# A change to a kernel

A Trainium2 kernel in Tile for eight cores. Each change is traced through the code before it is run; then its result is given, and at the end why.

## The inputs

From the reference program:

~~~python
kernel_name = 'mk_seq_preln_d1_jaxref_r8_fae5c9'
_drawn_inputs = setup_float32
def setup_float32(seed: int=0):
    np.random.seed(seed)
    _w = jnp.asarray
    def _L0_attn_setup():
        import math
        import jax, jax.numpy as jnp
        import numpy as np
        B, T, D = (2, 256, 256)
        H = 16
        HD = D // H
        key = jax.random.key(0)
        k1, k2, k3 = jax.random.split(key, 3)
        x = jax.random.normal(k1, (B, T, D), dtype=jnp.float32)
        w_attn = jax.random.normal(k2, (D, 3 * D), dtype=jnp.float32) * (1.0 / math.sqrt(D))
        w_proj = jax.random.normal(k3, (D, D), dtype=jnp.float32) * (1.0 / math.sqrt(D))
        return {'x': x, 'w_attn': w_attn, 'w_proj': w_proj}
    _L0_attn_in = _L0_attn_setup()
    def _L0_ffn_setup():
        import jax, jax.numpy as jnp
        import numpy as np
        from jax import lax
        H = 256
        I = 128
        E = 32
        K = 4
        SH_I = 256
        EPS = 1e-06
        def _rmsnorm(x, w, eps=EPS):
            var = jnp.mean(jnp.square(x.astype(jnp.float32)), axis=-1, keepdims=True)
            return (x * lax.rsqrt(var + eps)).astype(x.dtype) * w
        key = jax.random.key(0)
        ks = jax.random.split(key, 8)
        s = lambda d: 1.0 / np.sqrt(d)
        return {'x': jax.random.normal(ks[0], (2, 256, H), jnp.float32), 'norm_w': jnp.ones((H,), jnp.float32), 'router_w': jax.random.normal(ks[1], (E, H), jnp.float32) * s(H), 'w1': jax.random.normal(ks[2], (E, H, 2 * I), jnp.float32) * s(H), 'w2': jax.random.normal(ks[3], (E, I, H), jnp.float32) * s(I), 'sg': jax.random.normal(ks[4], (H, SH_I), jnp.float32) * s(H), 'su': jax.random.normal(ks[5], (H, SH_I), jnp.float32) * s(H), 'sd': jax.random.normal(ks[6], (SH_I, H), jnp.float32) * s(SH_I)}
    _L0_ffn_in = _L0_ffn_setup()
    _d = {'L0_attn_x': _L0_attn_in['x'], 'L0_attn_w_attn': _L0_attn_in['w_attn'], 'L0_attn_w_proj': _L0_attn_in['w_proj'], 'L0_ffn_norm_w': _L0_ffn_in['norm_w'], 'L0_ffn_router_w': _L0_ffn_in['router_w'], 'L0_ffn_w1': _L0_ffn_in['w1'], 'L0_ffn_w2': _L0_ffn_in['w2'], 'L0_ffn_sg': _L0_ffn_in['sg'], 'L0_ffn_su': _L0_ffn_in['su'], 'L0_ffn_sd': _L0_ffn_in['sd']}
    _x0 = _d['L0_attn_x']
    _d['L0_attn_x'] = jax.random.normal(jax.random.fold_in(jax.random.key(0), 1), (1, 1024, 256), dtype=_x0.dtype)
    del _x0
    return _d
def setup_float32(seed=0):
    import zlib
    import numpy as np
    out = dict(_drawn_inputs(seed))
    spreads = {'L0_ffn_norm_w': (1.0, 0.2)}
    factors = {}
    for name, (base, spread) in spreads.items():
        noise = np.random.default_rng([zlib.crc32(name.encode()), seed]).standard_normal(out[name].shape)
        drawn = base * np.exp(spread * noise) if base else spread * noise
        out[name] = jnp.asarray(drawn.astype(out[name].dtype))
    for name, factor in factors.items():
        out[name] = (out[name] * factor).astype(out[name].dtype)
    return out
def setup_inputs():
    return {k: jnp.asarray(v).astype(jnp.bfloat16) for k, v in setup_float32(0).items()}
~~~

## The kernel

This version passes the check below.

~~~python
from concourse import mybir
import concourse.bass as bass
ACT = mybir.ActivationFunctionType
ALU = mybir.AluOpType
BF = mybir.dt.bfloat16
F32 = mybir.dt.float32
G8 = [list(range(8))]
E = 32
def input_shard_spec():
    return {"L0_attn_x": (None, ("core_a", "core_b", "hbm"), None)}
def kernel(tc, ins, outs):
    nc = tc.nc
    x, wat, wpr = ins["L0_attn_x"], ins["L0_attn_w_attn"], ins["L0_attn_w_proj"]
    out = outs[0]
    PE, DVE, POOL, SP = mybir.EngineType.PE, mybir.EngineType.DVE, mybir.EngineType.Pool, mybir.EngineType.SP
    ACTE = mybir.EngineType.Activation
    from contextlib import ExitStack
    with ExitStack() as es:
        cst = es.enter_context(tc.sbuf_pool(name="cst", bufs=1))
        wk = es.enter_context(tc.sbuf_pool(name="wk", bufs=1))
        rot = es.enter_context(tc.sbuf_pool(name="rot", bufs=3))
        pbig = es.enter_context(tc.psum_pool(name="pbig", bufs=2))
        pms = es.enter_context(tc.psum_pool(name="pms", bufs=1))
        pacc = es.enter_context(tc.psum_pool(name="pacc", bufs=1))
        es.enter_context(tc.manual_schedule(engines={PE, DVE, POOL, ACTE, SP}))
        xs = cst.tile([128, 256], BF, name="xs")
        nc.sync.dma_start(out=xs[:], in_=x[0])
        watt = cst.tile([128, 2, 768], BF, name="watt")
        nc.scalar.dma_start(out=watt[:], in_=wat[:, :].rearrange("(k p) c -> p k c", p=128))
        rws = cst.tile([E, 256], BF, name="rws")
        nc.sync.dma_start(out=rws[:], in_=ins["L0_ffn_router_w"][:, :])
        nw = cst.tile([128, 2], BF, name="nw")
        nc.sync.dma_start(out=nw[:], in_=ins["L0_ffn_norm_w"][:].rearrange("(k p) -> p k", p=128))
        wpro = cst.tile([128, 2, 256], BF, name="wpro")
        nc.sync.dma_start(out=wpro[:], in_=wpr[:, :].rearrange("(k p) c -> p k c", p=128))
        wd = []
        def wload(o, i, after=None):
            d = nc.sync.dma_start(out=o, in_=i)
            if after is None and len(wd) >= 11:
                after = wd[-4]
            if after is not None:
                tc.add_manual_dep(d.ins, after.ins.name, mybir.DependencyInfo(
                    mybir.DependencyClass.Sync, mybir.DependencyReason.DATA), reason="pace")
            wd.append(d)
        w1 = cst.tile([128, E + 2, 2, 256], BF, name="w1")
        w2 = cst.tile([128, E + 2, 256], BF, name="w2")
        sg = ins["L0_ffn_sg"][:, :].rearrange("(k p) (s c) -> p s k c", p=128, s=2)
        su = ins["L0_ffn_su"][:, :].rearrange("(k p) (s c) -> p s k c", p=128, s=2)
        for s in range(2):
            wload(w1[:, s, :, 0:128], sg[:, s])
            wload(w1[:, s, :, 128:256], su[:, s])
        w1v = ins["L0_ffn_w1"][:, :, :].rearrange("e (k p) c -> p e k c", p=128)
        w2v = ins["L0_ffn_w2"][:, :, :].rearrange("e p c -> p e c")
        wload(w1[:, 2:4], w1v[:, 0:2])
        wload(w2[:, 0:2, :], ins["L0_ffn_sd"][:, :].rearrange("(s p) c -> p s c", p=128))
        wload(w1[:, 4:6], w1v[:, 2:4])
        wsrc = cst.tile([128, 512], BF, name="wsrc")
        nc.vector.memset(wsrc[:], 0.0)
        wps = pacc.tile([128, 512], F32, name="wps", tag="macc")
        def warm_pe(n):
            for _ in range(n):
                nc.tensor.matmul(wps[:], wsrc[:, 0:128], wsrc[:], start=True, stop=True)
        warm_pe(8)
        ident = cst.tile([128, 128], BF, name="ident")
        nc.gpsimd.memset(ident[:], 0.0)
        nc.gpsimd.affine_select(out=ident[:], in_=ident[:], pattern=[[-1, 128]], compare_op=ALU.not_equal,
                                fill=1.0, base=0, channel_multiplier=1)
        mhalf = cst.tile([128, 1], F32, name="mhalf")
        nc.gpsimd.memset(mhalf[:], -0.5)
        cmask = cst.tile([128, 128], BF, name="cmask")
        nc.gpsimd.memset(cmask[:], 3e38)
        nc.gpsimd.affine_select(out=cmask[:], in_=cmask[:], pattern=[[1, 128]], compare_op=ALU.is_ge,
                                fill=0.0, base=0, channel_multiplier=-1)
        vaug = wk.tile([128, 8, 2, 17], BF, name="vaug")
        nc.vector.memset(vaug[:], 1.0)
        qka = wk.tile([64, 2, 8, 128], BF, name="qka")
        nc.vector.memset(qka[0:33, 1].bitcast(F32), 1.0019378662109375)
        nc.vector.memset(qka[0:33, 0], 0.0)
        warm = cst.tile([1, 1], F32, name="warm")
        nc.scalar.activation(warm[:], mhalf[0:1, :], ACT.Exp)
        def tile_on(sl, shape, dt, name):
            return wk.tile([128] + shape, dt, name=name)[sl]
        def ln_stats(src, sl, nm, mul=1.0, eps=1e-5):
            st = tile_on(sl, [6], F32, f"st{nm}")
            nc.vector.bn_stats(st, src)
            mv = tile_on(sl, [2], F32, f"mv{nm}")
            nc.vector.bn_aggr(mv, st)
            ve = tile_on(sl, [1], F32, f"ve{nm}")
            nc.vector.tensor_scalar(ve, mv[:, 1:2], mul, eps, ALU.mult, ALU.add)
            r = tile_on(sl, [1], F32, f"r{nm}")
            nc.gpsimd.tensor_tensor(r, ve, mhalf[sl, :], ALU.pow)
            return mv, r
        mv0, r0 = ln_stats(xs[:], slice(0, 128), "0")
        chunks = [(0, 4), (4, 8)]
        xrx = wk.tile([128, 256], BF, name="xrx")
        yr = [wk.tile([128, 2, 8, 16], BF, name=f"yr{ci}") for ci in range(2)]
        oc = [wk.tile([128, qb - qa, 256], BF, name=f"oc{ci}") for ci, (qa, qb) in enumerate(chunks)]
        cc = es.enter_context(tc.collective(
            replica_groups=G8, shared_outs=[qka[:], vaug[:], xrx[:]] + [t[:] for t in yr] + [t[:] for t in oc], sems=7))
        sqk, sv, sx, sy0, sy1, so0, so1 = cc.sems
        sy, so = (sy0, sy1), (so0, so1)
        inc = cc.remote_dma_broadcast_einops(xrx[:], xs[:], remote_sem=sx, rearrange="R (S i) d -> S (R i) d",
                                             sizes=dict(S=8))
        cc.wait_inc(sx, inc, acquire=[xrx[:]])
        xn = wk.tile([128, 256], BF, name="xn")
        nc.vector.tensor_scalar(xn[:], xs[:], mv0[:, 0:1], r0[:, 0:1], ALU.subtract, ALU.mult)
        xnT = wk.tile([128, 2, 128], BF, name="xnT")
        tp = pms.tile([128, 2, 128], BF, name="tp", tag="ms")
        for k in range(2):
            nc.tensor.transpose(tp[:, k, :], xn[:, k * 128:(k + 1) * 128], ident[:])
        nc.vector.tensor_copy(xnT[:], tp[:])
        qkp = [pbig.tile([128, 2, 128], F32, name=f"qkp{g}", tag="big") for g in range(2)]
        vp = pms.tile([128, 256], F32, name="vp", tag="gb")
        for g in range(2):
            for s in range(2):
                c0 = s * 256 + g * 128
                for k in range(2):
                    nc.tensor.matmul(qkp[g][:, s, :], watt[:, k, c0:c0 + 128], xnT[:, k, :], start=k == 0, stop=k == 1)
        for k in range(2):
            nc.tensor.matmul(vp[:], xnT[:, k, :], watt[:, k, 512:768], start=k == 0, stop=k == 1)
        qk = [wk.tile([128, 2, 128], BF, name=f"qk{g}") for g in range(2)]
        nc.vector.tensor_copy(qk[0][:], qkp[0][:])
        nc.scalar.copy(qk[1][:], qkp[1][:])
        vs = wk.tile([128, 256], BF, name="vs")
        evac = nc.vector.tensor_copy(vs[:], vp[:])
        wload(w2[:, 2:4], w2v[:, 0:2], after=evac)
        wload(w2[:, 4:6], w2v[:, 2:4])
        for b in range(4, E, 2):
            wload(w1[:, 2 + b:4 + b], w1v[:, b:b + 2])
            if b % 4 == 2:
                wload(w2[:, b:b + 4], w2v[:, b - 2:b + 2])
        inc = 0
        for g in range(2):
            inc += cc.remote_dma_broadcast_einops(qka[32 * g + 1:32 * g + 17], qk[g][:], remote_sem=sqk,
                                                  rearrange="R (S p) a t -> S p a R t")
        cc.wait_inc(sqk, inc, acquire=[qka[:]])
        inc = cc.remote_dma_broadcast_einops(vaug[:, :, :, 0:16], vs[:].rearrange("t (g s d) -> t g s d", g=2, s=8),
                                             remote_sem=sv, rearrange="R t g S d -> S t R g d")
        cc.wait_inc(sv, inc, acquire=[vaug[:]])
        rwT = cst.tile([128, 2, E], BF, name="rwT")
        tpr = pms.tile([128, 2, E], BF, name="tpr", tag="ms")
        for k in range(2):
            nc.tensor.transpose(tpr[:, k, :], rws[:, k * 128:(k + 1) * 128], ident[0:E, 0:E])
        nc.vector.tensor_copy(rwT[:], tpr[:])
        yps = {}
        def scores(ci, kb):
            qa, qb = chunks[ci]
            q0 = max(qa, kb)
            N = (qb - q0) * 128
            sp = pbig.tile([128, 2, 512], F32, name="sp", tag="big")
            for h in range(2):
                r = slice(32 * h, 32 * h + 17)
                nc.tensor.matmul(sp[:, h, 0:N], qka[r, 1, kb, :], qka[r, 0, q0:qb, :], start=True, stop=True)
            pt = rot.tile([128, 2, 512], BF, name="pt", tag="pt", bufs=4)
            nc.scalar.activation(pt[:, :, 0:N], sp[:, :, 0:N], ACT.Exp, scale=0.25)
            return pt
        def mask(ci, kb, pt):
            if kb >= chunks[ci][0]:
                nc.vector.tensor_tensor(pt[:, :, 0:128], pt[:, :, 0:128],
                                        cmask[:].unsqueeze(1).broadcast_to([128, 2, 128]), ALU.min)
        def values(ci, kb, pt):
            qa, qb = chunks[ci]
            q0 = max(qa, kb)
            if kb == 0:
                yps[ci] = pacc.tile([128, qb - qa, 2, 17], F32, name=f"yps{ci}", tag="yacc")
            for qt in range(q0, qb):
                for h in range(2):
                    nc.tensor.matmul(yps[ci][:, qt - qa, h, :], pt[:, h, (qt - q0) * 128:(qt - q0 + 1) * 128],
                                     vaug[:, kb, h, :], start=kb == 0 and qt == qa and h == 0, stop=kb == qt,
                                     skip_group_check=True)
        def yout(ci):
            qa, qb = chunks[ci]
            nq = qb - qa
            rec = wk.tile([128, nq, 2, 1], F32, name=f"rec{ci}")
            nc.vector.reciprocal(rec[:], yps[ci][:, :, :, 16:17])
            y = wk.tile([128, nq, 2, 16], BF, name=f"y{ci}")
            nc.vector.tensor_tensor(y[:], yps[ci][:, :, :, 0:16], rec[:].broadcast_to([128, nq, 2, 16]), ALU.mult)
            inc = 0
            for g in range(2):
                inc += cc.remote_dma_broadcast_einops(yr[ci][16 * qa:16 * qb, g], y[:, :, g, :], remote_sem=sy[ci],
                                                      rearrange="R (S i) q d -> S (q i) R d", sizes=dict(S=8))
            cc.wait_inc(sy[ci], inc, acquire=[yr[ci][:]])
        units = [(ci, kb) for ci, (qa, qb) in enumerate(chunks) for kb in range(qb)]
        st = [dict(), dict()]
        def pre(ci):
            c = st[ci]
            qa, qb = chunks[ci]
            T = (qb - qa) * 16
            sl = slice(16 * qa, 16 * qb)
            idt = ident[sl, sl]
            yT = wk.tile([128, 2, T], BF, name=f"yT{ci}")
            tp = pms.tile([128, 2, T], BF, name="tpy", tag="ms")
            for g in range(2):
                nc.tensor.transpose(tp[:, g, :], yr[ci][sl, g], idt)
            yield "T1"
            nc.vector.tensor_copy(yT[:], tp[:])
            yield "T1c"
            pp = pms.tile([128, 256], F32, name="pp", tag="ms")[sl]
            for g in range(2):
                nc.tensor.matmul(pp, yT[:, g, :], wpro[:, g, :], start=g == 0, stop=g == 1)
            x1 = tile_on(sl, [256], F32, f"x1{ci}")
            yield "T2"
            nc.vector.tensor_tensor(x1, pp, xrx[sl], ALU.add)
            s6 = tile_on(sl, [6], F32, f"s6{ci}")
            nc.vector.bn_stats(s6, x1)
            yield "x1"
            mv = tile_on(sl, [2], F32, f"mvc{ci}")
            nc.vector.bn_aggr(mv, s6)
            ve2 = tile_on(sl, [2], F32, f"ve2{ci}")
            r2 = tile_on(sl, [2], F32, f"r2{ci}")
            nc.vector.tensor_scalar(ve2[:, 0:1], mv[:, 1:2], 1.0 + 1e-6, 1e-11, ALU.mult, ALU.add)
            nc.gpsimd.tensor_tensor(r2[:, 0:1], ve2[:, 0:1], mhalf[sl, :], ALU.pow)
            nc.vector.tensor_scalar(ve2[:, 1:2], mv[:, 1:2], 1e-5, None, ALU.add)
            nc.gpsimd.tensor_tensor(r2[:, 1:2], ve2[:, 1:2], mhalf[sl, :], ALU.pow)
            yield "stats"
            h0 = tile_on(sl, [256], BF, f"h0{ci}")
            nc.vector.tensor_scalar(h0, x1, mv[:, 0:1], r2[:, 0:1], ALU.subtract, ALU.mult)
            yield "h0"
            tph = pms.tile([128, 2, T], BF, name="tph", tag="ms")
            for k in range(2):
                nc.tensor.transpose(tph[:, k, :], h0[:, k * 128:(k + 1) * 128], idt)
            yield "T3"
            hT = c["hT"] = wk.tile([128, 2, T], BF, name=f"hT{ci}")
            nc.vector.tensor_tensor(hT[:], tph[:], nw[:].unsqueeze(2).broadcast_to([128, 2, T]), ALU.mult)
            yield "hT"
            lp = pms.tile([128, E], F32, name="lp", tag="ms")[sl]
            for k in range(2):
                nc.tensor.matmul(lp, hT[:, k, :], rwT[:, k, :], start=k == 0, stop=k == 1)
            yield "router"
            top = tile_on(sl, [8], F32, f"top{ci}")
            nc.vector.max(top, lp)
            nm = tile_on(sl, [1], F32, f"nm{ci}")
            nc.vector.tensor_scalar(nm, top[:, 0:1], -1.0, None, ALU.mult)
            ex = tile_on(sl, [E], F32, f"ex{ci}")
            nc.scalar.activation(ex, lp, ACT.Exp, bias=nm[:, 0:1])
            yield "ex"
            gs = tile_on(sl, [1], F32, f"gs{ci}")
            gm = tile_on(sl, [E], F32, f"gm{ci}")
            nc.vector.scalar_tensor_tensor(gm, lp, top[:, 3:4], ex, ALU.is_ge, ALU.mult, accum_out=gs)
            gr = tile_on(sl, [1], F32, f"gr{ci}")
            nc.vector.reciprocal(gr, gs)
            gt = tile_on(sl, [E], BF, f"gt{ci}")
            nc.vector.tensor_scalar(gt, gm, gr[:, 0:1], 0.5, ALU.mult, ALU.mult)
            yield "gt"
            tg = pms.tile([E, T], BF, name="tg", tag="ms")
            nc.tensor.transpose(tg[:], gt, idt)
            yield "T5"
            gT = c["gT"] = wk.tile([E, T], BF, name=f"gT{ci}")
            nc.vector.tensor_copy(gT[:], tg[:])
            yield "gT"
            res = c["res"] = tile_on(sl, [256], F32, f"res{ci}")
            nc.gpsimd.tensor_scalar(res, x1, mv[:, 0:1], r2[:, 1:2], ALU.subtract, ALU.mult)
            nc.gpsimd.tensor_tensor(res, res, x1, ALU.add)
            yield "res"
        GE = 8
        groups = [(0, 2)] + [(e, min(GE, E + 2 - e)) for e in range(2, E + 2, GE)]
        bufs = {}
        def moe_up(g):
            ci, gi = seq[g]
            e, n = groups[gi]
            gu = pbig.tile([128, 2, GE, 64], F32, name="gu", tag="big")
            bufs[g] = dict(gu=gu)
            for s in range(2):
                for j in range(n):
                    for k in range(2):
                        nc.tensor.matmul(gu[:, s, j, :], w1[:, e + j, k, s * 128:(s + 1) * 128], st[ci]["hT"][:, k, :],
                                         start=k == 0, stop=k == 1)
        def moe_tanh(g):
            n, b = groups[seq[g][1]][1], bufs[g]
            b["th"] = rot.tile([128, GE, 64], BF, name="th", tag="th")
            nc.scalar.activation(b["th"][:, 0:n], b["gu"][:, 0, 0:n], ACT.Tanh, scale=0.5)
            b["u"] = rot.tile([128, GE, 64], BF, name="u", tag="u")
            nc.scalar.copy(b["u"][:, 0:n], b["gu"][:, 1, 0:n])
        def moe_silu(g):
            n, b = groups[seq[g][1]][1], bufs[g]
            b["a"] = rot.tile([128, GE, 64], BF, name="a", tag="a")
            nc.vector.scalar_tensor_tensor(b["a"][:, 0:n], b["th"][:, 0:n], 1.0, b["gu"][:, 0, 0:n], ALU.add, ALU.mult)
        def moe_gates(g):
            ci, gi = seq[g]
            e, n = groups[gi]
            b = bufs[g]
            gb = b["gb"] = pms.tile([128, GE, 64], F32, name="gb", tag="gb")
            for j in range(n):
                nc.tensor.matmul(gb[:, j, :], ident[0:E, e - 2 + j:e - 1 + j].broadcast_to([E, 128]), st[ci]["gT"][:],
                                 start=True, stop=True)
        def moe_gcopy(g):
            n, b = groups[seq[g][1]][1], bufs[g]
            b["gbs"] = rot.tile([128, GE, 64], BF, name="gbs", tag="gbs")
            nc.scalar.copy(b["gbs"][:, 0:n], b["gb"][:, 0:n])
        def moe_mul(g):
            gi = seq[g][1]
            n, b = groups[gi][1], bufs[g]
            a, u = b["a"][:, 0:n], b["u"][:, 0:n]
            if gi == 0:
                nc.vector.scalar_tensor_tensor(a, a, 0.5, u, ALU.mult, ALU.mult)
            else:
                nc.vector.tensor_tensor(a, a, u, ALU.mult)
                nc.vector.tensor_tensor(a, a, b["gbs"][:, 0:n], ALU.mult)
        def moe_down(g):
            ci, gi = seq[g]
            a = bufs[g]["a"]
            c = st[ci]
            e, n = groups[gi]
            if gi == 0:
                c["yacc"] = pacc.tile([128, 2, 64], F32, name=f"yacc{ci}", tag="macc")
            for j in range(n):
                for d in range(2):
                    nc.tensor.matmul(c["yacc"][:, d, :], w2[:, e + j, d * 128:(d + 1) * 128], a[:, j, :],
                                     start=e + j == 0 and d == 0, stop=e + j == E + 1, skip_group_check=True)
        def fin(ci):
            c = st[ci]
            qa, qb = chunks[ci]
            nq = qb - qa
            T = nq * 16
            sl = slice(16 * qa, 16 * qb)
            yT2 = wk.tile([128, 2, T], BF, name=f"yT2{ci}")
            nc.vector.tensor_copy(yT2[:], c["yacc"][:])
            tpo = pms.tile([128, 256], BF, name="tpo", tag="ms")[sl]
            for d in range(2):
                nc.tensor.transpose(tpo[:, d * 128:(d + 1) * 128], yT2[:, d, :], ident[:])
            o = tile_on(sl, [256], BF, f"o{ci}")
            nc.vector.tensor_tensor(o, tpo, c["res"], ALU.add)
            inc = cc.remote_dma_broadcast_einops(oc[ci][:], o, remote_sem=so[ci],
                                                 repeat="R (q i) d -> S (R i) q d", sizes=dict(q=nq))
            cc.wait_inc(so[ci], inc, acquire=[oc[ci][:]])
            nc.sync.dma_start(out=out[0, qa * 128:qb * 128, :].rearrange("(q p) d -> p q d", p=128), in_=oc[ci][:])
        ng = len(groups)
        seq = [(ci, gi) for ci in range(2) for gi in range(ng)]
        moe_ops = dict(u=moe_up, t=moe_tanh, s=moe_silu, g=moe_gates, c=moe_gcopy, m=moe_mul, d=moe_down)
        pts = {}
        preA = pre(0)
        preB = pre(1)
        def run(words):
            for w in words.split():
                if w[0] in "SMV" and w[1] in "AB" and w[2:].isdigit():
                    u = ("AB".index(w[1]), int(w[2:]))
                    if w[0] == "S":
                        pts[u] = scores(*u)
                    elif w[0] == "M":
                        mask(*u, pts[u])
                    else:
                        values(*u, pts.pop(u))
                elif w == "yA":
                    yout(0)
                elif w == "yB":
                    yout(1)
                elif w[:2] in ("a:", "b:"):
                    got = next(preA if w[0] == "a" else preB)
                    assert got == w[2:], (got, w)
                elif w[:2] == "fi":
                    fin("AB".index(w[3]))
                elif w[:1] in moe_ops and w[1:].isdigit():
                    moe_ops[w[:1]](int(w[1:]))
                else:
                    assert w[:4] == "warm", w
                    warm_pe(int(w[4:]))
        run("""SA0 SA1 MA0 MA1 SA2 VA0 MA2 SA3 VA1 MA3 SB0 VA2 VA3 yA SB1 SB2 VB0 SB3 VB1 a:T1 a:T1c SB4 a:T2 VB2 a:x1
               SB5 VB3 a:stats MB4 SB6 VB4 MB5 SB7 VB5 MB6 VB6 a:h0 a:T3 MB7 a:hT VB7 a:router u0 yB a:ex t0 u1 t1
               s0 a:gt m0 a:T5 a:gT g1 c1 s1 a:res m1 u2 t2 s2 b:T1 b:T1c d0 g2 c2 m2 b:T2 b:x1
               u3 t3 d1 s3 b:stats g3 c3 m3 b:h0 u4 t4 d2 b:T3 b:hT s4 g4 c4 b:router b:ex m4 b:gt
               d3 u5 t5 s5 m5 b:T5 b:gT u6 t6 s6 d4 finA g6 c6 m6 b:res
               u7 t7 s7 d5 g7 c7 m7 u8 t8 s8 d6 g8 c8 m8 u9 t9 s9 d7 g9 c9 m9 d8 d9
               finB""")
~~~

## The check

Each version is built for the chip and then run in the instruction-level simulator with its race detector on. The run must end, and the outputs must be finite and agree with the reference within bounds. A version can fail by a data race, a semaphore race, a deadlock, NaN or inf, wrong values, a read of memory that it has not written, or a refusal by the build. The simulator fills memory that was never written with NaN and refuses most reads of bytes that still belong to an earlier tile. Tile gives a tile its slot at its first write; tiles of one tag take their slots in the order in which the code first writes them, while other ready work may be reordered; a deadlock over slots is found when the kernel is built. The race detector takes semaphore waits and drains, with what follows from them, as order. Queue order serves between TensorE's matmuls and transposes, except in the row-tile case below; on another engine it does not order a compute instruction's write after an earlier compute instruction's read, whatever the distance. It also counts as data races, when nothing orders them, two engines on one PSUM bank and 32-partition quadrant, reads included; two matmuls from different row tiles of one tiling mode into one bank and quadrant; and two Pool instructions in which different Q7 cores both read or both write the same 16 partitions, the cores being counted from each operand's start partition. A wait on an engine's compute instruction covers its earlier compute instructions. Most reads of SBUF or PSUM bytes last written under another tensor's name are refused, padding included.

## Change 1, to the kernel above

~~~diff
--- before.py
+++ after.py
@@ -71,6 +71,12 @@
         nc.gpsimd.memset(cmask[:], 3e38)
         nc.gpsimd.affine_select(out=cmask[:], in_=cmask[:], pattern=[[1, 128]], compare_op=ALU.is_ge,
                                 fill=0.0, base=0, channel_multiplier=-1)
+        hsel = cst.tile([128, 8], BF, name="hsel")
+        nc.gpsimd.memset(hsel[:], 1.0)
+        nc.gpsimd.affine_select(out=hsel[:], in_=hsel[:], pattern=[[-16, 8]], compare_op=ALU.is_ge,
+                                fill=0.0, base=0, channel_multiplier=1)
+        nc.gpsimd.affine_select(out=hsel[:], in_=hsel[:], pattern=[[16, 8]], compare_op=ALU.is_ge,
+                                fill=0.0, base=15, channel_multiplier=-1)
         vaug = wk.tile([128, 8, 2, 17], BF, name="vaug")
         nc.vector.memset(vaug[:], 1.0)
         qka = wk.tile([64, 2, 8, 128], BF, name="qka")
@@ -93,11 +99,12 @@
         mv0, r0 = ln_stats(xs[:], slice(0, 128), "0")
         chunks = [(0, 4), (4, 8)]
         xrx = wk.tile([128, 256], BF, name="xrx")
+        nrx = wk.tile([128, 8], BF, name="nrx")
         yr = [wk.tile([128, 2, 8, 16], BF, name=f"yr{ci}") for ci in range(2)]
         oc = [wk.tile([128, qb - qa, 256], BF, name=f"oc{ci}") for ci, (qa, qb) in enumerate(chunks)]
         cc = es.enter_context(tc.collective(
-            replica_groups=G8, shared_outs=[qka[:], vaug[:], xrx[:]] + [t[:] for t in yr] + [t[:] for t in oc], sems=7))
-        sqk, sv, sx, sy0, sy1, so0, so1 = cc.sems
+            replica_groups=G8, shared_outs=[qka[:], vaug[:], xrx[:], nrx[:]] + [t[:] for t in yr] + [t[:] for t in oc], sems=8))
+        sqk, sv, sx, sy0, sy1, so0, so1, sf = cc.sems
         sy, so = (sy0, sy1), (so0, so1)
         inc = cc.remote_dma_broadcast_einops(xrx[:], xs[:], remote_sem=sx, rearrange="R (S i) d -> S (R i) d",
                                              sizes=dict(S=8))
@@ -137,49 +144,128 @@
         inc = cc.remote_dma_broadcast_einops(vaug[:, :, :, 0:16], vs[:].rearrange("t (g s d) -> t g s d", g=2, s=8),
                                              remote_sem=sv, rearrange="R t g S d -> S t R g d")
         cc.wait_inc(sv, inc, acquire=[vaug[:]])
+        nps = pms.tile([128, 2, 2, 8], F32, name="nps", tag="ms")
+        sq = wk.tile([128, 2, 2, 128], BF, name="sq")
+        for g in range(2):
+            nc.vector.tensor_tensor(sq[:, g], qk[g][:], qk[g][:], ALU.mult)
+            for a in range(2):
+                nc.tensor.matmul(nps[:, g, a, :], sq[:, g, a, :], hsel[:], start=True, stop=True)
+        nmax = wk.tile([128, 1], BF, name="nmax")
+        nc.vector.tensor_reduce(nmax[:], nps[:], mybir.AxisListType.XYZ, ALU.max)
+        inc = cc.remote_dma_broadcast_einops(nrx[:].rearrange("p (r f) -> p r f", f=1), nmax[:], remote_sem=sf,
+                                             repeat="R p f -> S p R f")
+        cc.wait_inc(sf, inc, acquire=[nrx[:]])
         rwT = cst.tile([128, 2, E], BF, name="rwT")
         tpr = pms.tile([128, 2, E], BF, name="tpr", tag="ms")
         for k in range(2):
             nc.tensor.transpose(tpr[:, k, :], rws[:, k * 128:(k + 1) * 128], ident[0:E, 0:E])
         nc.vector.tensor_copy(rwT[:], tpr[:])
         yps = {}
+        sps, allpt, ran, exped, masked, summed = {}, {}, [], set(), set(), set()
         def scores(ci, kb):
+            u = (ci, kb)
             qa, qb = chunks[ci]
             q0 = max(qa, kb)
             N = (qb - q0) * 128
-            sp = pbig.tile([128, 2, 512], F32, name="sp", tag="big")
+            sp = sps[u] = pbig.tile([128, 2, 512], F32, name="sp", tag="big")
             for h in range(2):
                 r = slice(32 * h, 32 * h + 17)
                 nc.tensor.matmul(sp[:, h, 0:N], qka[r, 1, kb, :], qka[r, 0, q0:qb, :], start=True, stop=True)
-            pt = rot.tile([128, 2, 512], BF, name="pt", tag="pt", bufs=4)
-            nc.scalar.activation(pt[:, :, 0:N], sp[:, :, 0:N], ACT.Exp, scale=0.25)
-            return pt
-        def mask(ci, kb, pt):
+            ran.append(u)
+        def exps(ci, kb):
+            u = (ci, kb)
+            qa, qb = chunks[ci]
+            N = (qb - max(qa, kb)) * 128
+            if u not in allpt:
+                allpt[u] = rot.tile([128, 2, 512], BF, name="pt", tag="pt", bufs=8)
+            nc.scalar.activation(allpt[u][:, :, 0:N], sps[u][:, :, 0:N], ACT.Exp, scale=0.25)
+            exped.add(u)
+        def mask(ci, kb):
+            u = (ci, kb)
             if kb >= chunks[ci][0]:
-                nc.vector.tensor_tensor(pt[:, :, 0:128], pt[:, :, 0:128],
+                nc.vector.tensor_tensor(allpt[u][:, :, 0:128], allpt[u][:, :, 0:128],
                                         cmask[:].unsqueeze(1).broadcast_to([128, 2, 128]), ALU.min)
-        def values(ci, kb, pt):
+            masked.add(u)
+        def values(ci, kb):
+            u = (ci, kb)
             qa, qb = chunks[ci]
             q0 = max(qa, kb)
-            if kb == 0:
+            if ci not in yps:
                 yps[ci] = pacc.tile([128, qb - qa, 2, 17], F32, name=f"yps{ci}", tag="yacc")
             for qt in range(q0, qb):
                 for h in range(2):
-                    nc.tensor.matmul(yps[ci][:, qt - qa, h, :], pt[:, h, (qt - q0) * 128:(qt - q0 + 1) * 128],
+                    nc.tensor.matmul(yps[ci][:, qt - qa, h, :], allpt[u][:, h, (qt - q0) * 128:(qt - q0 + 1) * 128],
                                      vaug[:, kb, h, :], start=kb == 0 and qt == qa and h == 0, stop=kb == qt,
                                      skip_group_check=True)
+            summed.add(u)
+        ys = {}
         def yout(ci):
             qa, qb = chunks[ci]
             nq = qb - qa
             rec = wk.tile([128, nq, 2, 1], F32, name=f"rec{ci}")
             nc.vector.reciprocal(rec[:], yps[ci][:, :, :, 16:17])
-            y = wk.tile([128, nq, 2, 16], BF, name=f"y{ci}")
+            y = ys[ci] = wk.tile([128, nq, 2, 16], BF, name=f"y{ci}")
             nc.vector.tensor_tensor(y[:], yps[ci][:, :, :, 0:16], rec[:].broadcast_to([128, nq, 2, 16]), ALU.mult)
+        def ysend(ci):
+            qa, qb = chunks[ci]
+            y = ys[ci]
             inc = 0
             for g in range(2):
                 inc += cc.remote_dma_broadcast_einops(yr[ci][16 * qa:16 * qb, g], y[:, :, g, :], remote_sem=sy[ci],
                                                       rearrange="R (S i) q d -> S (q i) R d", sizes=dict(S=8))
             cc.wait_inc(sy[ci], inc, acquire=[yr[ci][:]])
+        def guard(step):
+            if step == 3:
+                red = gd["red"] = wk.tile([128, 1], BF, name="red")
+                nc.vector.tensor_reduce(red[:], nrx[:], mybir.AxisListType.X, ALU.max)
+            elif step == 4:
+                rps = gd["rps"] = pms.tile([1, 128], F32, name="rps", tag="ms")
+                nc.tensor.matmul(rps[:], gd["red"][:], ident[:], start=True, stop=True)
+            elif step == 5:
+                m1 = wk.tile([1, 1], F32, name="m1")
+                nc.vector.tensor_reduce(m1[:], gd["rps"][:], mybir.AxisListType.X, ALU.max)
+                fl = gd["fl"] = wk.tile([1, 1], mybir.dt.int32, name="fl")
+                nc.vector.tensor_scalar(fl[:], m1[:], 280.0, None, ALU.is_gt)
+            elif step == 6:
+                gd["rv"] = nc.values_load(gd["fl"][:], engines=[PE, DVE, POOL, ACTE])
+            else:
+                with tc.If(gd["rv"] > 0):
+                    shift()
+                    for u in list(ran):
+                        scores(*u)
+                        exps(*u)
+                        mask(*u)
+                        if u in summed:
+                            values(*u)
+        def shift():
+            qmask = wk.tile([128, 128], F32, name="qmask")
+            nc.gpsimd.memset(qmask[:], 3e38)
+            nc.gpsimd.affine_select(out=qmask[:], in_=qmask[:], pattern=[[-1, 128]], compare_op=ALU.is_ge,
+                                    fill=-1e30, base=0, channel_multiplier=1)
+            mx = wk.tile([128, 16], F32, name="mx")
+            for h in range(2):
+                r = slice(32 * h, 32 * h + 17)
+                for qt in range(8):
+                    sp = pbig.tile([128, 2, 512], F32, name="sp", tag="big")
+                    n = qt + 1
+                    for b in range(0, n, 4):
+                        w = min(4, n - b)
+                        nc.tensor.matmul(sp[:, b // 4, 0:w * 128], qka[r, 0, qt, :], qka[r, 1, b:b + w, :],
+                                         start=True, stop=True)
+                    d = sp[:, qt // 4, (qt % 4) * 128:(qt % 4 + 1) * 128]
+                    nc.vector.tensor_tensor(d, d, qmask[:], ALU.min)
+                    nc.vector.tensor_reduce(mx[:, 8 * h + qt:8 * h + qt + 1], sp[:].rearrange("p a b -> p (a b)")[:, 0:n * 128],
+                                            mybir.AxisListType.X, ALU.max)
+            nmx = wk.tile([128, 16], BF, name="nmx")
+            nc.vector.tensor_scalar(nmx[:], mx[:], -1.0, None, ALU.mult)
+            for h in range(2):
+                sp = pbig.tile([128, 2, 512], F32, name="sp", tag="big")
+                for qt in range(8):
+                    nc.tensor.matmul(sp[32 * h:32 * h + 1, qt // 4, (qt % 4) * 128:(qt % 4 + 1) * 128],
+                                     nmx[:, 8 * h + qt:8 * h + qt + 1], ident[:], start=True, stop=True)
+                nc.vector.tensor_copy(qka[32 * h:32 * h + 1, 0, :, :],
+                                      sp[32 * h:32 * h + 1].rearrange("p a (b t) -> p (a b) t", t=128))
+        gd = {}
         units = [(ci, kb) for ci, (qa, qb) in enumerate(chunks) for kb in range(qb)]
         st = [dict(), dict()]
         def pre(ci):
@@ -201,18 +287,18 @@
             x1 = tile_on(sl, [256], F32, f"x1{ci}")
             yield "T2"
             nc.vector.tensor_tensor(x1, pp, xrx[sl], ALU.add)
+            yield "x1"
             s6 = tile_on(sl, [6], F32, f"s6{ci}")
             nc.vector.bn_stats(s6, x1)
-            yield "x1"
+            yield "bn"
             mv = tile_on(sl, [2], F32, f"mvc{ci}")
             nc.vector.bn_aggr(mv, s6)
             ve2 = tile_on(sl, [2], F32, f"ve2{ci}")
             r2 = tile_on(sl, [2], F32, f"r2{ci}")
             nc.vector.tensor_scalar(ve2[:, 0:1], mv[:, 1:2], 1.0 + 1e-6, 1e-11, ALU.mult, ALU.add)
+            yield "ag"
             nc.gpsimd.tensor_tensor(r2[:, 0:1], ve2[:, 0:1], mhalf[sl, :], ALU.pow)
-            nc.vector.tensor_scalar(ve2[:, 1:2], mv[:, 1:2], 1e-5, None, ALU.add)
-            nc.gpsimd.tensor_tensor(r2[:, 1:2], ve2[:, 1:2], mhalf[sl, :], ALU.pow)
-            yield "stats"
+            yield "pw"
             h0 = tile_on(sl, [256], BF, f"h0{ci}")
             nc.vector.tensor_scalar(h0, x1, mv[:, 0:1], r2[:, 0:1], ALU.subtract, ALU.mult)
             yield "h0"
@@ -226,11 +312,12 @@
             lp = pms.tile([128, E], F32, name="lp", tag="ms")[sl]
             for k in range(2):
                 nc.tensor.matmul(lp, hT[:, k, :], rwT[:, k, :], start=k == 0, stop=k == 1)
-            yield "router"
+            yield "rt"
             top = tile_on(sl, [8], F32, f"top{ci}")
             nc.vector.max(top, lp)
             nm = tile_on(sl, [1], F32, f"nm{ci}")
             nc.vector.tensor_scalar(nm, top[:, 0:1], -1.0, None, ALU.mult)
+            yield "tp"
             ex = tile_on(sl, [E], F32, f"ex{ci}")
             nc.scalar.activation(ex, lp, ACT.Exp, bias=nm[:, 0:1])
             yield "ex"
@@ -248,10 +335,12 @@
             gT = c["gT"] = wk.tile([E, T], BF, name=f"gT{ci}")
             nc.vector.tensor_copy(gT[:], tg[:])
             yield "gT"
+            nc.gpsimd.tensor_scalar(ve2[:, 1:2], mv[:, 1:2], 1e-5, None, ALU.add)
+            nc.gpsimd.tensor_tensor(r2[:, 1:2], ve2[:, 1:2], mhalf[sl, :], ALU.pow)
             res = c["res"] = tile_on(sl, [256], F32, f"res{ci}")
             nc.gpsimd.tensor_scalar(res, x1, mv[:, 0:1], r2[:, 1:2], ALU.subtract, ALU.mult)
             nc.gpsimd.tensor_tensor(res, res, x1, ALU.add)
-            yield "res"
+            yield "rs"
         GE = 8
         groups = [(0, 2)] + [(e, min(GE, E + 2 - e)) for e in range(2, E + 2, GE)]
         bufs = {}
@@ -267,13 +356,15 @@
                                          start=k == 0, stop=k == 1)
         def moe_tanh(g):
             n, b = groups[seq[g][1]][1], bufs[g]
-            b["th"] = rot.tile([128, GE, 64], BF, name="th", tag="th")
+            b["th"] = rot.tile([128, GE, 64], BF, name="th", tag="th", bufs=4)
             nc.scalar.activation(b["th"][:, 0:n], b["gu"][:, 0, 0:n], ACT.Tanh, scale=0.5)
-            b["u"] = rot.tile([128, GE, 64], BF, name="u", tag="u")
+        def moe_u(g):
+            n, b = groups[seq[g][1]][1], bufs[g]
+            b["u"] = rot.tile([128, GE, 64], BF, name="u", tag="u", bufs=4)
             nc.scalar.copy(b["u"][:, 0:n], b["gu"][:, 1, 0:n])
         def moe_silu(g):
             n, b = groups[seq[g][1]][1], bufs[g]
-            b["a"] = rot.tile([128, GE, 64], BF, name="a", tag="a")
+            b["a"] = rot.tile([128, GE, 64], BF, name="a", tag="a", bufs=4)
             nc.vector.scalar_tensor_tensor(b["a"][:, 0:n], b["th"][:, 0:n], 1.0, b["gu"][:, 0, 0:n], ALU.add, ALU.mult)
         def moe_gates(g):
             ci, gi = seq[g]
@@ -285,7 +376,7 @@
                                  start=True, stop=True)
         def moe_gcopy(g):
             n, b = groups[seq[g][1]][1], bufs[g]
-            b["gbs"] = rot.tile([128, GE, 64], BF, name="gbs", tag="gbs")
+            b["gbs"] = rot.tile([128, GE, 64], BF, name="gbs", tag="gbs", bufs=4)
             nc.scalar.copy(b["gbs"][:, 0:n], b["gb"][:, 0:n])
         def moe_mul(g):
             gi = seq[g][1]
@@ -295,7 +386,10 @@
                 nc.vector.scalar_tensor_tensor(a, a, 0.5, u, ALU.mult, ALU.mult)
             else:
                 nc.vector.tensor_tensor(a, a, u, ALU.mult)
-                nc.vector.tensor_tensor(a, a, b["gbs"][:, 0:n], ALU.mult)
+        def moe_gmul(g):
+            n, b = groups[seq[g][1]][1], bufs[g]
+            a = b["a"][:, 0:n]
+            nc.vector.tensor_tensor(a, a, b["gbs"][:, 0:n], ALU.mult)
         def moe_down(g):
             ci, gi = seq[g]
             a = bufs[g]["a"]
@@ -315,49 +409,45 @@
             sl = slice(16 * qa, 16 * qb)
             yT2 = wk.tile([128, 2, T], BF, name=f"yT2{ci}")
             nc.vector.tensor_copy(yT2[:], c["yacc"][:])
+            yield "f1"
             tpo = pms.tile([128, 256], BF, name="tpo", tag="ms")[sl]
             for d in range(2):
                 nc.tensor.transpose(tpo[:, d * 128:(d + 1) * 128], yT2[:, d, :], ident[:])
+            yield "f2"
             o = tile_on(sl, [256], BF, f"o{ci}")
             nc.vector.tensor_tensor(o, tpo, c["res"], ALU.add)
+            yield "f3"
             inc = cc.remote_dma_broadcast_einops(oc[ci][:], o, remote_sem=so[ci],
                                                  repeat="R (q i) d -> S (R i) q d", sizes=dict(q=nq))
             cc.wait_inc(so[ci], inc, acquire=[oc[ci][:]])
             nc.sync.dma_start(out=out[0, qa * 128:qb * 128, :].rearrange("(q p) d -> p q d", p=128), in_=oc[ci][:])
+            yield "f4"
         ng = len(groups)
         seq = [(ci, gi) for ci in range(2) for gi in range(ng)]
-        moe_ops = dict(u=moe_up, t=moe_tanh, s=moe_silu, g=moe_gates, c=moe_gcopy, m=moe_mul, d=moe_down)
-        pts = {}
-        preA = pre(0)
-        preB = pre(1)
+        unit_ops = dict(S=scores, E=exps, M=mask, V=values)
+        chunk_ops = dict(n=yout, x=ysend)
+        moe_ops = dict(u=moe_up, t=moe_tanh, v=moe_u, s=moe_silu, g=moe_gates, c=moe_gcopy, m=moe_mul, q=moe_gmul,
+                       d=moe_down)
+        chains = {"a": pre(0), "b": pre(1), "A": fin(0), "B": fin(1)}
         def run(words):
             for w in words.split():
-                if w[0] in "SMV" and w[1] in "AB" and w[2:].isdigit():
-                    u = ("AB".index(w[1]), int(w[2:]))
-                    if w[0] == "S":
-                        pts[u] = scores(*u)
-                    elif w[0] == "M":
-                        mask(*u, pts[u])
-                    else:
-                        values(*u, pts.pop(u))
-                elif w == "yA":
-                    yout(0)
-                elif w == "yB":
-                    yout(1)
-                elif w[:2] in ("a:", "b:"):
-                    got = next(preA if w[0] == "a" else preB)
+                if ":" in w:
+                    got = next(chains[w[0]])
                     assert got == w[2:], (got, w)
-                elif w[:2] == "fi":
-                    fin("AB".index(w[3]))
-                elif w[:1] in moe_ops and w[1:].isdigit():
-                    moe_ops[w[:1]](int(w[1:]))
+                elif w[0] == "G":
+                    guard(int(w[1:]))
+                elif w[0] == "W":
+                    warm_pe(int(w[1:]))
+                elif w[0] in unit_ops:
+                    unit_ops[w[0]]("AB".index(w[1]), int(w[2:]))
+                elif w[0] in chunk_ops:
+                    chunk_ops[w[0]]("AB".index(w[1]))
                 else:
-                    assert w[:4] == "warm", w
-                    warm_pe(int(w[4:]))
-        run("""SA0 SA1 MA0 MA1 SA2 VA0 MA2 SA3 VA1 MA3 SB0 VA2 VA3 yA SB1 SB2 VB0 SB3 VB1 a:T1 a:T1c SB4 a:T2 VB2 a:x1
-               SB5 VB3 a:stats MB4 SB6 VB4 MB5 SB7 VB5 MB6 VB6 a:h0 a:T3 MB7 a:hT VB7 a:router u0 yB a:ex t0 u1 t1
-               s0 a:gt m0 a:T5 a:gT g1 c1 s1 a:res m1 u2 t2 s2 b:T1 b:T1c d0 g2 c2 m2 b:T2 b:x1
-               u3 t3 d1 s3 b:stats g3 c3 m3 b:h0 u4 t4 d2 b:T3 b:hT s4 g4 c4 b:router b:ex m4 b:gt
-               d3 u5 t5 s5 m5 b:T5 b:gT u6 t6 s6 d4 finA g6 c6 m6 b:res
-               u7 t7 s7 d5 g7 c7 m7 u8 t8 s8 d6 g8 c8 m8 u9 t9 s9 d7 g9 c9 m9 d8 d9
-               finB""")
+                    moe_ops[w[0]](int(w[1:]))
+        run("""SA0 SA1 EA0 G3 G4 EA1 SA2 MA0 G5 G6 VA0 EA2 SA3 MA1 VA1 EA3 MA2 SB0 MA3 SB1 EB0 VA2 VA3 G7 nA EB1
+               SB2 xA VB0 EB2 SB3 VB1 EB3 SB4 VB2 a:T1 EB4 SB5 a:T1c VB3 a:T2 EB5 MB4 SB6 a:x1 VB4 EB6 SB7 MB5 a:bn
+               VB5 EB7 MB6 MB7 VB6 a:ag VB7 nB a:pw xB a:h0 a:T3 a:hT a:rt u0 a:tp u1 a:ex t0 a:gt v0 s0 m0 b:T1 u2
+               t1 b:T1c v1 s1 m1 b:T2 t2 u3 b:x1 v2 s2 b:bn a:T5 m2 d0 t3 b:ag a:gT u4 v3 b:pw s3 a:rs b:h0 g1 t4
+               m3 b:T3 b:hT c1 s4 b:rt u5 v4 g2 b:tp u6 c2 q1 m4 b:ex t5 b:gt v5 g3 t6 d1 q2 c3 b:T5 d2 b:gT s5 v6
+               b:rs q3 u7 s6 m5 m6 u8 t7 v7 g4 t8 d3 c4 s7 v8 g6 q4 u9 c6 m7 q6 d4 t9 g7 v9 A:f1 s8 d5 c7 d6 s9 g8
+               A:f2 q7 c8 m8 d7 m9 g9 q8 A:f3 c9 d8 A:f4 q9 d9 B:f1 B:f2 B:f3 B:f4""")
~~~

### Trace

1. Hunks in order.
- `hsel` [128,8]: three Pool instructions.
- `nrx` [128,8] and an eighth semaphore `sf`; `shared_outs` and `sems=8`.
- `nps` (tag "ms"), `sq`, `nmax`, and a broadcast into `nrx`.
- `scores` split into `scores` and `exps`; dictionaries `sps`, `allpt`, a list `ran`, sets `exped`, `masked`, `summed`; "pt" goes from 4 to 8 slots.
- `yout` split into `yout` and `ysend`.
- `guard` and `shift`: a runtime `tc.If`, tag "big" inside it, `rps` (tag "ms"), `red`, `m1`, `fl`.
- `pre` has more yields, and the `ve2[:, 1:2]` add moves from DVE to Pool.
- MoE split into `moe_u` and `moe_gmul`; "th", "u", "a", "gbs" get 4 slots.
- `fin` becomes a generator; `run` has a new word list.

2. `hsel`: the value stays 1 where p-16j >= 0 and 15+16j-p >= 0, so column j selects partitions 16j..16j+15. Each instruction covers all 128 partitions from partition 0, so core k always handles its own 16. Closed.

3. `nps`: 2x2x8 fp32 is 128 bytes in one bank. Each matmul has K=128, M=128, N=8, with `start=True` on disjoint columns and nothing accumulating, so cleared bits do no harm. `sq` is written by DVE before PE reads it. `nmax` is a max, not a sum, into bf16. The "ms" order is `tp`, `nps`, `tpr`: `tensor_copy(xnT[:], tp[:])` precedes `nps`, and the reduce of `nps` precedes `tpr`. Closed.

4. `nrx`: the broadcast puts one column per sender, eight in all. `cc.wait_inc(sf, inc, acquire=[nrx[:]])` covers the arrivals, and only `guard(3)` reads it. `sf` is used by nothing else. Closed.

5. Guard operands: `red` [128,1] against `ident` gives `rps` [1,128]; PE writes PSUM and DVE reads it. `G4` is followed by `G5` before the next "ms" writer, `a:T1`. `fl` is int32, written before `values_load`. Is the branch taken? Each quantity is a sum of 16 squares of projections. LayerNorm gives xn unit variance and `w_attn` is scaled by 1/sqrt(256), so the terms are near unit normal. The mean is 16 and the extreme over some 32,000 sums is about 60. The test is `> 280.0`, so the `If` body is skipped on these inputs.

6. Word list around the guard, tag "big" (two slots). `qkp0`, `qkp1` are tiles 0 and 1; SA0, SA1 are 2 and 3. EA0 precedes SA2 (4), EA1 precedes SA3 (5, first written after SA2), EA2 precedes SB0 (6), EA3 precedes SB1 (7). The order is satisfiable. At `G7`, `ran` = A0, A1, A2, A3, B0, B1. The exponentials done are A0..A3 and B0. The word `EB1` comes after `G7`: `VA2 VA3 G7 nA EB1`. So SB1 is written before the `If` and consumed after it.

7. What does building the `If` do to the Python state of B1? The loop is `for u in list(ran): scores(*u); exps(*u); mask(*u)`. `scores` executes `sp = sps[u] = pbig.tile(...)` unconditionally. After the block is traced, `sps[(1,1)]` names the tile created inside the `If`, whatever happens at run time. The sets `exped` and `masked` are filled but never consulted. The inside call `exps(1,1)` also creates `allpt[(1,1)]` there, since B1 was not yet in `allpt`.

8. `EB1` after the guard runs `nc.scalar.activation(allpt[u][:, :, 0:N], sps[u][:, :, 0:N], ...)` with N = 3 or 4 blocks: q0 = max(4,1) = 4, N = 512. Its source is the inner tile. The only writers of that tile are the two matmuls inside the `If`, which do not execute. The bytes computed by the outer SB1 belong to tile 7, which no instruction ever reads outside the block.

9. Could the slot coincide, so that the values are right anyway? Inside the block, `shift` makes 16+2 "big" tiles and the loop makes 6, so 24 tiles: indices 8 to 31. B1's inner tile is index 31, odd like 7, so with two alternating slots it would hold the same two banks, and the numbers would even be B1's scores. The check, however, refuses most reads of bytes last written under another tensor's name, and most reads of bytes that still belong to an earlier tile. On the skipped path those bytes were last written as tile 7. If the slot differed, the data would be older scores under yet another name. Either way the read is refused. This is a finding.

10. The other units: A0..A3 and B0 have their outer exponentials done, and no later word reads `sps` for them. Their `pt` tiles stay the same objects, because `if u not in allpt` keeps them. `pt` of B1 is first written inside, but `EB1` outside rewrites all 512 columns of both heads before `VB1`. `yps[0]` is kept by `if ci not in yps`. Only `sps[(1,1)]` is lost.

11. "big" in the MoE: u2 follows t0 v0 s0; u3 follows t1 v1 s1; u6 follows t4 v4 s4; u7 follows s5; u8 follows t6 v6 s6; u9 follows t7 v7 s7. "a": s4 after d0, s5 after d1, s7 after d3, s8 after d4, s9 after d5. "gb": c1 before g2, c2 before g3, c3 before g4, c4 before g6, c7 before g8. `yacc` B starts at d5, after `A:f1`. No slot cycle appears.

12. "ms" with chains interleaved: `a:gt` (last read of `lp`) precedes `b:T1`; `b:x1` precedes `a:T5`; `a:gT` precedes `b:T3`; `b:gT` precedes `A:f2`; `A:f3` precedes `B:f2`. Closed. The moved Pool add writes `ve2[:, 1:2]`, which the following pow reads on the same partitions, so on the same cores. The Trainium skill warns that Pool instructions do not form a barrier between Q7 cores, but here each core reads of `ve2[:, 1:2]` only what it wrote, and Tile makes the pow wait for the add. Closed.

13. Bank sum: "big" 2x2, "ms" 1, "gb" 1, "macc" 1, "yacc" 1, which is 8 as before. SBUF growth is about 13 KiB over a modest total. Closed.

14. Ranking: the one certain fault is `EB1` reading `sps[(1,1)]`, rebound inside the untaken `If` to a tile never written on this path. It is met on every schedule, right after the guard and before any later stage. The forecast is a refused read of memory not written under that tile.

Verdict before the run: it reads memory that it has not written, or goes out of bounds (chance of passing: 7 in 100).

### Result

The version read memory that it had not written, or went out of bounds.

~~~text
concourse.bass_interp.WorkerFailure: Worker process crashed during simulation: 1 (exit code 1), 2 (exit code 1), 3 (exit code 1), 4 (exit code 1), 5 (exit code 1), 6 (exit code 1), 7 (exit code 1), 8 (exit code 1)
Worker 1 raised RuntimeError: Attempt to read data for psum tensor sp_467 (id: 39) accessed memory that's potentially conflicting with
- sp_307 (line 170, id: 14)
(The other workers' errors are in this exception's `raised`, and on stderr.)
~~~

## Trying a fix

Steps 7 and 8 found this: `sp_467` (id 39) is the tile to which the untaken `If` rebinds `sps[(1,1)]`, and `EB1` reads it. Id 14, 25 tiles earlier, is SB0's `sp_307`, so the slot is not step 9's. `EB1` must precede `G7`.

~~~diff
--- before.py
+++ after.py
@@ -445,5 +445,5 @@
                 else:
                     moe_ops[w[0]](int(w[1:]))
-        run("""SA0 SA1 EA0 G3 G4 EA1 SA2 MA0 G5 G6 VA0 EA2 SA3 MA1 VA1 EA3 MA2 SB0 MA3 SB1 EB0 VA2 VA3 G7 nA EB1
+        run("""SA0 SA1 EA0 G3 G4 EA1 SA2 MA0 G5 G6 VA0 EA2 SA3 MA1 VA1 EA3 MA2 SB0 MA3 SB1 EB0 VA2 VA3 EB1 G7 nA
                SB2 xA VB0 EB2 SB3 VB1 EB3 SB4 VB2 a:T1 EB4 SB5 a:T1c VB3 a:T2 EB5 MB4 SB6 a:x1 VB4 EB6 SB7 MB5 a:bn
                VB5 EB7 MB6 MB7 VB6 a:ag VB7 nB a:pw xB a:h0 a:T3 a:hT a:rt u0 a:tp u1 a:ex t0 a:gt v0 s0 m0 b:T1 u2
~~~

`EB1` now reads the tile that SB1 wrote, and `allpt[(1, 1)]` exists before the branch, so no score tile crosses `G7`. A taken branch still recomputes B1 in full. Slot counts stay as they were; now six `pt` tiles of eight come before the guard, and every score tile is used up. The remaining risk is a fault that the early stop hid, in the slot order across the skipped branch or in the later interleaving; a recount of the tags found none. Chance of passing: 77 in 100.

The patched version passed the check.

The pass confirms that moving `EB1` ahead of `G7` cures the refused read; the patched version was not run on a chip. "is SB0's", and with it "so the slot is not step 9's", goes beyond the message, which names no unit and no slot: both rest on counting ids as consecutive PSUM tiles. The pass does not prove the taken branch, skipped if the flag is 0, as step 5 estimates. `scores` still rebinds `sps[u]` inside the `If`: a unit scored but not exponentiated before `G7` would fail again.

## Why change 1 failed

The rule, from the check's text, is that most reads of SBUF or PSUM bytes last written under another tensor's name are refused. A Python rebinding made while an `If` body is traced holds whether or not the body runs, so a word after the block must not read what only the block wrote. Before the change `scores` wrote and exponentiated its tile in one call, and there was no `If`.

On a chip the skipped path leaves the bank as it was. If the inner tile shares the outer B1 tile's banks, the chip would read B1's own scores; if it shares B0's, it would read B0's. Slot choice is not printed, so harm is unclear (not run).

The trace in hindsight. Steps 7 to 9 decided it. Step 9's count holds: 18 tiles in `shift` plus 6 in the loop make 24, indices 8 to 31. Its two alternating slots are an assumption that nothing printed confirms.

Step 8 is false in "N = 3 or 4 blocks": `q0 = max(4, 1)` gives exactly 4 blocks, 512 columns. Step 2 holds, in the values of `hsel` and in its core mapping from start partition 0.

The flag being 0 rested in step 5 on an estimate of about 60 against 280; the refused read fits it. Steps 11 to 13 are supported by the patched version's pass, for the simulator only.

To carry over. When a block under a runtime condition is traced by calling the same helpers as the main path, check every dictionary entry those helpers rebind, and whether any later word outside the block still reads it.
